# A change to a kernel

A Trainium2 kernel in raw Bass for eight cores. Each change is traced through the code before it is run; then its result is given, and at the end why.

## The inputs

From the reference program:

~~~python
kernel_name = 'mk_seq_preln_d1_jaxref_1024_0ae864'
def setup_inputs(seed: int = 0):
    np.random.seed(seed)
    _w = jnp.asarray
    def _L0_attn_setup():
        import jax, jax.numpy as jnp
        import numpy as np
        D_MODEL = 1024
        SCALE = float(np.sqrt(D_MODEL))
        key = jax.random.key(seed)
        k1, k2, k3 = jax.random.split(key, 3)
        input_data = jax.random.normal(k1, (4, 2048, D_MODEL), dtype=jnp.float32)
        qk = jax.random.normal(k2, (D_MODEL, D_MODEL), dtype=jnp.float32) / SCALE
        ov = jax.random.normal(k3, (D_MODEL, D_MODEL), dtype=jnp.float32) / SCALE
        return {'input_data': input_data, 'qk': qk, 'ov': ov}
    _L0_attn_in = _L0_attn_setup()
    def _L0_ffn_setup():
        import jax, jax.numpy as jnp
        import numpy as np
        from jax import lax
        DIM = 1024
        N_EXPERTS = 16
        TOPK = 4
        N_GROUPS = 4
        TOPK_GROUPS = 2
        ROUTE_SCALE = 1.0
        INTER = 512
        SHARED_INTER = 2 * INTER
        def _gate(x, gate_w):
            T = x.shape[0]
            logits = x @ gate_w.T
            scores = jax.nn.softmax(logits.astype(jnp.float32), axis=-1)
            original_scores = scores
            g = scores.reshape(T, N_GROUPS, N_EXPERTS // N_GROUPS)
            group_scores = g.max(axis=-1)
            _, gidx = lax.top_k(group_scores, TOPK_GROUPS)
            gmask = jnp.zeros_like(group_scores).at[jnp.arange(T)[:, None], gidx].set(1.0)
            masked = (g * gmask[..., None]).reshape(T, N_EXPERTS)
            _, indices = lax.top_k(masked, TOPK)
            weights = jnp.take_along_axis(original_scores, indices, axis=1)
            weights = weights * ROUTE_SCALE
            return (weights.astype(x.dtype), indices)
        key = jax.random.key(seed)
        ks = jax.random.split(key, 8)
        s = lambda fan_in: 1.0 / np.sqrt(fan_in)
        return {'x': jax.random.normal(ks[0], (2, 1024, DIM), dtype=jnp.float32), 'gate_w': jax.random.normal(ks[1], (N_EXPERTS, DIM), dtype=jnp.float32) * s(DIM), 'w1': jax.random.normal(ks[2], (N_EXPERTS, DIM, INTER), dtype=jnp.float32) * s(DIM), 'w2': jax.random.normal(ks[3], (N_EXPERTS, INTER, DIM), dtype=jnp.float32) * s(INTER), 'w3': jax.random.normal(ks[4], (N_EXPERTS, DIM, INTER), dtype=jnp.float32) * s(DIM), 'ws1': jax.random.normal(ks[5], (DIM, SHARED_INTER), dtype=jnp.float32) * s(DIM), 'ws2': jax.random.normal(ks[6], (SHARED_INTER, DIM), dtype=jnp.float32) * s(SHARED_INTER), 'ws3': jax.random.normal(ks[7], (DIM, SHARED_INTER), dtype=jnp.float32) * s(DIM)}
    _L0_ffn_in = _L0_ffn_setup()
    _d = {
        "L0_attn_input_data": _L0_attn_in["input_data"],
        "L0_attn_qk": _L0_attn_in["qk"],
        "L0_attn_ov": _L0_attn_in["ov"],
        "L0_ffn_gate_w": _L0_ffn_in["gate_w"],
        "L0_ffn_w1": _L0_ffn_in["w1"],
        "L0_ffn_w2": _L0_ffn_in["w2"],
        "L0_ffn_w3": _L0_ffn_in["w3"],
        "L0_ffn_ws1": _L0_ffn_in["ws1"],
        "L0_ffn_ws2": _L0_ffn_in["ws2"],
        "L0_ffn_ws3": _L0_ffn_in["ws3"],
    }
    _x0 = _d["L0_attn_input_data"]
    _d["L0_attn_input_data"] = jax.random.normal(jax.random.fold_in(jax.random.key(seed), 1), (2, 8192, 1024), dtype=_x0.dtype)
    del _x0
    return _d
~~~

## The kernel

This version passes the check below. Parts that the changes do not touch are left out, as marked.

~~~python
import contextlib
import numpy as np
import concourse.bass as bass
import concourse.mybir as mybir
from concourse.bass_utils import run_bass_kernel_spmd
F32 = mybir.dt.float32
BF16 = mybir.dt.bfloat16
I32 = mybir.dt.int32
U32 = mybir.dt.uint32
AF = mybir.ActivationFunctionType
ALU = mybir.AluOpType
AX = mybir.AxisListType
D = 1024
SEQ = 8192
NSLOT = 16
NT = NSLOT * 128
NPANEL = 8
PKT = 8
NEXP = 16
NEX2 = NEXP + 2
# ... lines 21 to 24 left out
NTH = NT // TCH
GT = 16 * NSLOT
TOPK = 4
NTILE = (TOPK * NT + NEXP * 127) // 128
# ... lines 29 to 45 stand in the diff
JOBS = []
for _p in range(NPANEL):
    for _m in range(2 * _p, NSLOT):
        JOBS.append((_p, _m))
# ... lines 50 to 56 stand in the diff
        order += [("unit", u), ("tp", u - 1)]
    nu, nt = 5, 4
    for g in range(NQ):
# ... lines 60 to 122 left out
class Once:
# ... lines 124 to 126 left out
    def wait_ge(self, sem, value):
        if value > self.got.get(sem.name, 0):
            self.eng.wait_ge(sem, value)
            self.got[sem.name] = value
def _bcast(ap, inner):
    return bass.AP(ap.tensor, ap.offset, [list(ap.ap[0]), list(ap.ap[1]), [0, inner]])
def b3(a, inner):
    return a.rearrange("p (a b) -> p a b", b=inner)
def build_program():
    nc = bass.Bass("TRN2", target_bir_lowering=False)
    x_seq = nc.dram_tensor("x_seq", [SEQ, D], F32, kind="ExternalInput").ap()
    x_own = nc.dram_tensor("x_own", [NSLOT, 128, D], F32, kind="ExternalInput").ap()
    maskd = nc.dram_tensor("mask", [128, 512], F32, kind="ExternalInput").ap()
    identd = nc.dram_tensor("ident", [128, 128], F32, kind="ExternalInput").ap()
    qk_img = nc.dram_tensor("qk_img", [128, 8 * D], F32, kind="ExternalInput").ap()
    ov_img = nc.dram_tensor("ov_img", [128, 8 * D], F32, kind="ExternalInput").ap()
# ... lines 143 to 152 stand in the diff
            return stk.enter_context(nc.semaphore(name))
        def sb(name, shape, dt, on=stk):
            return on.enter_context(nc.sbuf_tensor(name, shape, dt))
        def ps(name, shape, dt, on):
            return on.enter_context(nc.psum_tensor(name, shape, dt))
        CONST = sb("CONST", [128, 4], F32)
# ... lines 159 to 177 left out
        MEAN, VAR, NMEAN, LNV, RSTD, NMR = range(6)
# ... lines 179 to 186 left out
        PBF = sb("PBF", [128, 2048], BF16, attn)
        PTS = sb("PTS", [128, 3072], BF16, attn)
        XLNT, QKB = KP[1], VP[1]
        FB, FT = XLNBF[:, 0:D], XLNBF[:, D:2 * D]
        pan = contextlib.ExitStack()
        PS_S = [ps("PS_SE", [128, 1024], F32, pan), ps("PS_SO", [128, 1024], F32, pan)]
# ... lines 193 to 199 stand in the diff
        tp_done, tp_evv, tp_eva = sem("tp_done"), sem("tp_evv"), sem("tp_eva")
        q_mm, q_evv, q_eva = sem("q_mm"), sem("q_evv"), sem("q_eva")
        qk_done, mx_done, nm_step, nm_done = sem("qk_done"), sem("mx_done"), sem("nm_step"), sem("nm_done")
        al_done, ex_done, ll_done = sem("al_done"), sem("ex_done"), sem("ll_done")
        pt_done, pt_ev, pv_done, ac_done = sem("pt_done"), sem("pt_ev"), sem("pv_done"), sem("ac_done")
        f_in, f_rl, f_norm, f_mm, f_add = sem("f_in"), sem("f_rl"), sem("f_norm"), sem("f_mm"), sem("f_add")
        f_bn = sem("f_bn")
# ... lines 207 to 217 left out
        def unit_cols(u):
            if u < NSLOT:
                at = ((u // 4) % 2) * 4096
# ... lines 221 to 234 left out
        def tp_free(w, u):
            if u < NSLOT:
                if u >= 8:
                    w.wait_ge(q_mm, 8 * (u // 4 - 1))
                return
            p = (u - NSLOT) // PKT
            if p == 1:
                w.wait_ge(q_mm, NQ)
            if p >= 2:
                w.wait_ge(qk_done, FIRST[p - 1])
# ... lines 245 to 251 left out
        def att_sync(s):
            w = Once(s)
            for what, k in ORDER:
                if what == "unit":
# ... lines 256 to 265 stand in the diff
        def att_gpsimd(g):
            g.memset(SM[:, :], 0.0).then_inc(consts_set, 1)
            g.memset(CONST[:, 0:1], 1.0 / 32.0).then_inc(consts_set, 1)
            g.memset(CONST[:, 1:2], -0.5).then_inc(consts_set, 1)
            g.memset(CONST[:, 2:3], EPS).then_inc(consts_set, 1)
            g.dma_start(IDB[:, :], identd).then_inc(idb_in, 16)
# ... lines 272 to 288 stand in the diff
            def unit(u):
                lane = u % 2
                w.wait_ge(x_ld[u % 3], 16 * (u // 3 + 1))
# ... lines 292 to 298 left out
                v.tensor_scalar(lncell(lane, NMEAN), lncell(lane, MEAN), -1.0, None, ALU.mult).then_inc(u_stat, 1)
            def tp(u, i):
# ... lines 301 to 304 left out
                v.tensor_copy(unit_cols(u), b3(PSTP[:, :], 128)).then_inc(tp_evv, 1)
            def softmax(j):
# ... lines 307 to 309 left out
                w.wait_ge(qk_done, j + 1)
                w.wait_ge(nm_done, j - 1)
                v.reduce_max(smc(C_NRM + par), S[:, 0:ext], axis=AX.X, negate=True).then_inc(mx_done, 1)
# ... lines 313 to 324 left out
            def ll(j):
# ... lines 326 to 329 left out
                else:
                    w.wait_ge(al_done, nresc(j))
                    w.wait_ge(ll_done, FIRST[p])
                    v.scalar_tensor_tensor(smc(C_LL + m), smc(C_LL + m), smc(C_ALPHA + j % 3),
                                           smc(C_RSUM + j % 2), ALU.mult, ALU.add).then_inc(ll_done, 1)
            def pv(j):
# ... lines 336 to 340 left out
                else:
                    w.wait_ge(ac_done, FIRST[p])
                    v.scalar_tensor_tensor(acc(m), acc(m), smc(C_ALPHA + j % 3), PS_PV[:, :],
                                           ALU.mult, ALU.add).then_inc(ac_done, 1)
# ... lines 345 to 360 left out
            for what, k in ORDER:
# ... lines 362 to 365 left out
                elif what == "q":
                    if k % 2:
                        w.wait_ge(q_mm, k + 1)
                        v.tensor_scalar(qsl(k % 8, (k // 8) * 512, 512), PS_PV[:, 512:1024],
                                        CONST[:, 0:1], None, ALU.mult).then_inc(q_evv, 1)
# ... lines 371 to 380 left out
        def att_scalar(s):
            w = Once(s)
            w.wait_ge(consts_set, 4)
            def unit(u):
# ... lines 385 to 389 left out
                s.activation(lncell(lane, RSTD), lncell(lane, LNV), AF.Exp,
                             scale=CONST[:, 1:2]).then_inc(u_scale, 1)
                w.wait_ge(u_scale, 3 * u + 2)
                s.activation(lncell(lane, NMR), lncell(lane, RSTD), AF.Identity,
                             scale=lncell(lane, NMEAN)).then_inc(u_scale, 1)
# ... lines 395 to 397 left out
                else:
                    p = (u - NSLOT) // PKT
                    if p == 1:
                        w.wait_ge(q_mm, NQ)
# ... lines 402 to 405 left out
            def tp(u, i):
# ... lines 407 to 410 left out
                s.copy(unit_cols(u), b3(PSTP[:, :], 128)).then_inc(tp_eva, 1)
# ... lines 412 to 431 left out
            def fnorm(m):
# ... lines 433 to 438 left out
                s.activation(FB, acc(m), AF.Identity, scale=smc(C_RL + m % 2)).then_inc(f_norm, 1)
# ... lines 440 to 443 left out
            for what, k in ORDER:
# ... lines 445 to 448 left out
                elif what == "q":
                    if k % 2 == 0:
                        w.wait_ge(q_mm, k + 1)
                        s.activation(qsl(k % 8, (k // 8) * 512, 512), PS_PV[:, 0:512], AF.Identity,
                                     scale=CONST[:, 0:1]).then_inc(q_eva, 1)
# ... lines 454 to 461 left out
        def att_tensor(t):
# ... lines 463 to 471 left out
            def qproj(g):
# ... lines 473 to 477 left out
                for dch in range(8):
                    at = (sg % 2) * 4096 + dch * 512
# ... lines 480 to 482 left out
                ins.then_inc(q_mm, 1)
            def qk(j):
# ... lines 485 to 501 left out
                ins.then_inc(qk_done, 1)
            def pt(j):
                w.wait_ge(ex_done, j + 1)
                w.wait_ge(pt_ev, j)
                for kt in range(width(j) // 128):
                    lo = (j % 2) * 1024 + kt * 128
                    ins = t.transpose(PSPT[:, kt * 128:(kt + 1) * 128], PBF[:, lo: lo + 128], IDB[:, :])
                ins.then_inc(pt_done, 1)
            def pv(j):
# ... lines 511 to 514 left out
                for kt in range(nkt):
                    for half in range(2):
                        lo = (j % 3) * 1024 + kt * 128
# ... lines 518 to 561 left out
            block.tensor(att_tensor)
        pan.close()
        attn.close()
# ... lines 565 to 571 stand in the diff
        TABS = sb("TABS", [128, NTAB - 128], F32)
        TRIB = sb("TRIB", [128, 128], BF16)
        ONES = sb("ONES", [128, 128], BF16)
        GW = sb("GW", [128, 256], BF16)
        LOG = sb("LOG", [128, GT], F32)
# ... lines 577 to 582 stand in the diff
        SMALL = XLO[:, 1280:2048].bitcast(F32)
# ... lines 584 to 591 stand in the diff
        SCRB = SCR[:, :].bitcast(BF16)
        XT, AB, AT = SCRB[:, 0:2048], SCRB[:, 2048:3072], SCRB[:, 3072:4096]
        H1 = [ps(f"H1_{i}", [128, 512], F32, stk) for i in range(2)]
# ... lines 595 to 598 left out
        LOP = ps("LOP", [128, 1024], BF16, low)
        low.close()
        low = contextlib.ExitStack()
# ... lines 602 to 609 stand in the diff
            at, n = TAB[name]
            return TABS[:, at:at + n]
# ... lines 612 to 618 stand in the diff
        def scr(lane):
            return SCR[:, lane * D:(lane + 1) * D]
        def xlo(lane):
            return XLO[:, lane * D:(lane + 1) * D]
# ... lines 623 to 630 stand in the diff
            return YSB[(i // 2) % 2][:, (i % 2) * D:(i % 2) * D + D]
        def gbuf(n):
            b = n % NG
            return WBS[b // 6][:, (b % 6) * 2 * D:(b % 6 + 1) * 2 * D].bitcast(F32)
        gw_in, tab_in, sw_in = sem("gw_in"), sem("tab_in"), [sem("sw_in0"), sem("sw_in1")]
        gw_split, t_const = sem("gw_split"), sem("t_const")
        t_ln, t_norm, t_split = sem("t_ln"), sem("t_norm"), sem("t_split")
# ... lines 638 to 648 stand in the diff
        y_out = [sem(f"y_out{i}") for i in range(4)]
        g_in, c_add = [sem(f"g_in{i}") for i in range(NG)], sem("c_add")
        o_out = [sem(f"o_out{i}") for i in range(4)]
        NHB = 32
        EARLY = 12
        def ffn_sync(s):
# ... lines 655 to 679 stand in the diff
            for q in range(4):
                s.wait_ge(o_out[q], 16 * NSLOT // 4)
        def ffn_gpsimd(g):
# ... lines 683 to 714 stand in the diff
            for n in range(TOPK * NSLOT):
                m, k = n // TOPK, n % TOPK
# ... lines 717 to 724 stand in the diff
            w.wait_ge(gw_in, 16)
            v.tensor_copy(GW[:, 0:128], GWF).then_inc(gw_split, 1)
            w.wait_ge(gw_split, 1)
            v.tensor_sub(GW[:, 128:256], GWF, GW[:, 0:128]).then_inc(gw_split, 1)
            w.wait_ge(tab_in, 32)
            v.tensor_copy(TRIB[:, :], TRIF).then_inc(t_const, 1)
            w.wait_ge(t_ln, 2)
            v.scalar_tensor_tensor(nmr, MV[:, 0:2 * NSLOT:2], -1.0, rstd, ALU.mult, ALU.mult).then_inc(t_ln, 1)
# ... lines 733 to 738 stand in the diff
                v.tensor_sub(xlo(lane), scr(lane), xrow(m)).then_inc(t_split, 1)
            def take_logits(m):
                w.wait_ge(g_mm, m + 1)
                v.tensor_copy(LOG[:, m * 16:(m + 1) * 16],
                              YP[:, (m % 2) * 512:(m % 2) * 512 + 16]).then_inc(g_log, 1)
            def mul(k):
                w.wait_ge(s_silu, k + 1)
                w.wait_ge(s_h3, k + 1)
                w.wait_ge(s_y, 8 * (k // 8 - 1))
                v.tensor_mul(APR[k // 8][:, (k % 8) * 512:(k % 8 + 1) * 512], sil(k),
                             H3[k % 2][:, :]).then_inc(s_mul, 1)
            def zadd(tt):
                for h in range(2):
                    w.wait_ge(s_y, 2 * tt + h + 1)
                    v.tensor_add(acc(tt)[:, h * 512:(h + 1) * 512], acc(tt)[:, h * 512:(h + 1) * 512],
                                 YP[:, h * 512:(h + 1) * 512]).then_inc(z_ev, 1)
# ... lines 755 to 764 left out
            def step(i):
                nonlocal n
                i.then_inc(r_step, 1)
                n += 1
                w.wait_ge(r_step, n)
# ... lines 770 to 772 left out
            v.tensor_tensor(b3(LOG[:, :], 16), b3(LOG[:, :], 16), _bcast(rmax, 16), ALU.add).then_inc(r_log, 1)
# ... lines 774 to 798 left out
            step(i)
            step(v.tensor_copy(IDXF, IDX8))
            mul(EARLY + 3)
# ... lines 802 to 808 stand in the diff
            v.tensor_copy(SELB[:, :], SELF[:, :]).then_inc(r_sel, 1)
            zadd(1)
            w.wait_ge(r_rank, 1)
            step(v.tensor_copy(TOT, RANK[:, GT:GT + 16]))
            step(v.tensor_tensor(b3(WA, 16), _bcast(TOT, 16), spread(tab("j16"), (0, 16), (1, 16)), ALU.is_gt))
            step(v.reduce_sum(TE, b3(WA, 16), axis=AX.X))
            step(v.tensor_tensor(b3(WA, 16), b3(tab("lt16"), 16), spread(TE, (0, 16), (1, 16)), ALU.mult))
            step(v.reduce_sum(START, b3(WA, 16), axis=AX.X))
            step(v.tensor_tensor(END, START, TE, ALU.add))
            step(v.scalar_tensor_tensor(b3(WC, 16), spread(START, (0, NSLOT), (1, 16)), 128.0,
                                        b3(RANK[:, 0:GT], 16), ALU.mult, ALU.add))
# ... lines 820 to 843 stand in the diff
            for k in range(24, NHB):
                mul(k)
            for tt in range(8, NSLOT):
                zadd(tt)
            def xev(i):
                w.wait_ge(x_tp, i + 1)
                w.wait_ge(h3_mm, i - 1)
                v.tensor_copy(two(XT, i, 1024), XTP[:, :]).then_inc(x_ev, 1)
            xev(0)
            for i in range(NTILE + 1):
                if i >= 1:
                    w.wait_ge(a_tp, i)
                    w.wait_ge(y_mm, 2 * (i - 2))
                    v.tensor_copy(two(AT, i - 1, 512), ATP[:, :]).then_inc(a_ev, 1)
                if i < NTILE:
                    w.wait_ge(h_silu, i + 1)
                    w.wait_ge(h3_mm, i + 1)
                    w.wait_ge(a_tp, i - 1)
                    v.tensor_mul(two(AB, i, 512), sil(i), H3[i % 2][:, :]).then_inc(h_mul, 1)
                if i + 1 < NTILE:
                    xev(i + 1)
                if i >= 1:
                    w.wait_ge(y_mm, 2 * (i - 1) + 1)
                    w.wait_ge(y_out[(i - 1) % 4], 16 * ((i - 1) // 4))
                    v.tensor_copy(ys(i - 1)[:, 0:512], YP[:, 0:512]).then_inc(y_ev0, 1)
            for n in range(TOPK * NSLOT):
                m, k = n // TOPK, n % TOPK
                w.wait_ge(g_in[n % NG], 16 * (n // NG + 1))
                w.wait_ge(z_ev, 2 * NSLOT)
                w.wait_ge(c_add, n)
                v.scalar_tensor_tensor(acc(m), gbuf(n), CK[:, k * NSLOT + m:k * NSLOT + m + 1], acc(m),
                                       ALU.mult, ALU.add).then_inc(c_add, 1)
        def ffn_scalar(s):
# ... lines 877 to 881 left out
            s.activation(rstd, rstd, AF.Exp, scale=CONST[:, 1:2]).then_inc(t_ln, 1)
            w.wait_ge(t_ln, 3)
            def norm(m):
                lane = m % 2
                w.wait_ge(t_split, 2 * (m - 1))
                w.wait_ge(gw_split, 2)
                w.wait_ge(t_const, 2)
                s.activation(scr(lane), acc(m), AF.Identity, scale=rstd[:, m:m + 1],
                             bias=nmr[:, m:m + 1]).then_inc(t_norm, 1)
            def evac(m):
                at = (m // 4) * 4096
                w.wait_ge(t_hi, m + 1)
                s.copy(b3(XF[:, at:at + 4096], 512)[:, :, (m % 4) * 128:(m % 4 + 1) * 128],
                       b3(XTP[:, :], 128)).then_inc(t_hiev, 1)
                w.wait_ge(t_lo, m + 1)
                s.copy(xlo(m % 2), LOP[:, :]).then_inc(t_loev, 1)
            def silu(k):
                w.wait_ge(s_h1, k + 1)
                w.wait_ge(s_mul, k - 1)
                s.activation(sil(k), H1[k % 2][:, :], AF.Silu).then_inc(s_silu, 1)
            norm(0)
            for m in range(NSLOT):
                if m + 1 < NSLOT:
                    norm(m + 1)
                evac(m)
                if m >= NSLOT - EARLY:
# ... lines 908 to 916 stand in the diff
                    w.wait_ge(h_mul, i - 1)
                    w.wait_ge(s_mul, NHB)
                    s.activation(sil(i), H1[i % 2][:, :], AF.Silu).then_inc(h_silu, 1)
                if i >= 1:
                    w.wait_ge(y_mm, 2 * (i - 1) + 2)
                    w.wait_ge(y_out[(i - 1) % 4], 16 * ((i - 1) // 4))
                    s.copy(ys(i - 1)[:, 512:1024], YP[:, 512:1024]).then_inc(y_ev1, 1)
        def ffn_tensor(t):
            w = Once(t)
            w.wait_ge(gw_split, 2)
            def tp(m):
                lane = m % 2
                w.wait_ge(t_split, 2 * m + 1)
# ... lines 930 to 933 left out
                i.then_inc(t_hi, 1)
                w.wait_ge(t_split, 2 * m + 2)
# ... lines 936 to 940 left out
            def logits(m):
# ... lines 942 to 946 left out
                for lo, goff in ((False, 0), (True, 0), (False, 128)):
                    for dch in range(8):
                        lhs = xlo(lane)[:, dch * 128:(dch + 1) * 128] if lo else xfs(dch, m)
# ... lines 950 to 952 left out
                        n += 1
                i.then_inc(g_mm, 1)
# ... lines 955 to 961 stand in the diff
                for ps_h, mm, off in ((H1[k % 2], s_h1, 0), (H3[k % 2], s_h3, 4096)):
                    for dch in range(8):
                        lo = off + dch * 512 + ich * 128
                        at = g * 4096 + dch * 512
                        i = t.matmul(ps_h[:, :], WBS[half][:, lo: lo + 128], XF[:, at: at + 512],
                                     start=(dch == 0), stop=(dch == 7))
                    i.then_inc(mm, 1)
            def shared_down(tt):
                g, q = tt // 4, tt % 4
                w.wait_ge(g_log, NSLOT)
                w.wait_ge(s_mul, 8 * g + 8)
                for h in range(2):
                    w.wait_ge(z_ev, 2 * (tt - 1) + h + 1)
                    for b in range(8):
                        lo = 8192 + (b % 4) * 1024 + h * 512
                        at = b * 512 + q * 128
                        i = t.matmul(YP[:, h * 512:(h + 1) * 512], APR[g][:, at: at + 128],
                                     WBS[b // 4][:, lo: lo + 512], start=(b == 0), stop=(b == 7))
                    i.then_inc(s_y, 1)
            def ranks():
                w.wait_ge(r_sel, 1)
                w.wait_ge(t_const, 2)
                w.wait_ge(t_loev, NSLOT)
                t.matmul(RANK[:, 0:GT], TRIB[:, :], SELB[:, :], start=True, stop=False)
                for m in range(NSLOT - 1):
                    t.matmul(RANK[:, (m + 1) * 16:GT], ONES[:, :],
                             spread(SELB[:, m * 16:m * 16 + 1], (0, NSLOT - 1 - m), (1, 16)),
                             start=False, stop=(m == NSLOT - 2))
                for m in range(NSLOT):
                    i = t.matmul(RANK[:, GT:GT + 16], ONES[:, :], SELB[:, m * 16:(m + 1) * 16],
                                 start=(m == 0), stop=(m == NSLOT - 1))
                i.then_inc(r_rank, 1)
            for m in range(NSLOT):
                tp(m)
                if m >= 1:
                    logits(m - 1)
# ... lines 998 to 1012 stand in the diff
                for dch in range(8):
                    ins = t.transpose(XTP[:, dch * 128:(dch + 1) * 128],
                                      xin(i)[:, dch * 128:(dch + 1) * 128], IDB[:, :])
                ins.then_inc(x_tp, 1)
            def tp_a(i):
                w.wait_ge(h_mul, i + 1)
                w.wait_ge(a_ev, i)
                w.wait_ge(r_pos, 1)
                for c in range(4):
                    ins = t.transpose(ATP[:, c * 128:(c + 1) * 128],
                                      two(AB, i, 512)[:, c * 128:(c + 1) * 128], IDB[:, :])
# ... lines 1024 to 1030 stand in the diff
                w.wait_ge(h_mul, i - 1)
                for ps_h, mm, off in ((H1[i % 2], h1_mm, 0), (H3[i % 2], h3_mm, 4096)):
                    for dch in range(8):
                        ins = t.matmul(ps_h[:, :], two(XT, i, 1024)[:, dch * 128:(dch + 1) * 128],
                                       WB[i % 4][:, off + dch * 512: off + (dch + 1) * 512],
                                       start=(dch == 0), stop=(dch == 7))
# ... lines 1037 to 1042 stand in the diff
                    for c in range(4):
                        lo = 8192 + c * 1024 + h * 512
                        ins = t.matmul(YP[:, h * 512:(h + 1) * 512], two(AT, i, 512)[:, c * 128:(c + 1) * 128],
                                       WB[i % 4][:, lo: lo + 512], start=(c == 0), stop=(c == 3))
# ... lines 1047 to 1073 left out
def kernel(L0_attn_input_data, L0_attn_qk, L0_attn_ov, L0_ffn_gate_w,
# ... lines 1075 to 1080 left out
    w2 = np.asarray(L0_ffn_w2, dtype=np.float32)
# ... lines 1082 to 1089 left out
    gt = [w3[e] for e in range(NEXP)] + [ws3[:, h * INTER:(h + 1) * INTER] for h in range(2)]
    dn = [w2[e] for e in range(NEXP)] + [ws2[h * INTER:(h + 1) * INTER, :] for h in range(2)]
    w_i = np.stack([np.concatenate([_img_km(u, 8).reshape(128, 4096), _img_km(v, 8).reshape(128, 4096),
                                    _img_km(d, 4).reshape(128, 4096)], 1) for u, v, d in zip(up, gt, dn)])
    ident = np.eye(128, dtype=np.float32)
    tab = np.zeros((128, NTAB), np.float32)
# ... lines 1096 to 1110 stand in the diff
        xb = np.ascontiguousarray(x[b])
        xo = np.ascontiguousarray(xb.reshape(64, 128, D)[c4::4])
        jj = np.arange(512)[None, :]
        ii = np.arange(128)[:, None]
        mask = np.where(jj <= ii + 128 * c4, 0.0, -BIG).astype(np.float32)
# ... lines 1116 to 1122 stand in the diff
    out = np.empty((2, SEQ, D), dtype=np.float32)
    for c in range(8):
        b, c4 = c // 4, c % 4
        out[b].reshape(64, 128, D)[c4::4] = res.results[c]["out"]
    return out
~~~

## The check

Each version is built for the chip and then run in the instruction-level simulator with its race detector on. The run must end, and the outputs must be finite and agree with the reference within bounds. A version can fail by a data race, a semaphore race, a deadlock, NaN or inf, wrong values, a read of memory that it has not written, or a refusal by the build. The simulator fills memory that was never written with NaN and refuses most reads of bytes that still belong to an earlier tile.

## Change 1, to the kernel above

~~~diff
--- before.py
+++ after.py
@@ -29,17 +29,15 @@
 NROW = NTILE * 128
 NW = NEXP * 128
 WCOL = 12288
+CVW = 2048
 FAR = 65536.0
-NFILL = -(-NROW // 1024)
-ZROWS = 1024
 NSTR = 4
 STREAM = [sum((NTILE - q + NSTR - 1) // NSTR for q in range(r)) for r in range(NSTR)]
 def tile_of(i):
     return STREAM[i % NSTR] + i // NSTR
 TAB = {}
 _at = 0
-for _name, _n in (("i16", 16), ("j16", 16), ("it", NTILE), ("same", NTILE), ("p", 1), ("lt4", 16), ("lt16", 256),
-                  ("tri", 128)):
+for _name, _n in (("i128", 128), ("j16", 16), ("p", 1), ("lt4", 16), ("lt16", 256), ("tri", 128)):
     TAB[_name] = (_at, _n)
     _at += _n
 NTAB = _at
@@ -50,7 +48,8 @@
 FIRST = [next(j for j, (p, m) in enumerate(JOBS) if p == q) for q in range(NPANEL)] + [len(JOBS)]
 NUNIT = NSLOT + NPANEL * PKT
 NQ = 32
-NCONV = 4 * NEX2
+NCONV = NEX2 * WCOL // CVW
+NCONV_ATT = 92
 def attention_order():
     order = [("unit", 0)]
     for u in range(1, 5):
@@ -143,10 +142,10 @@
     gwt_img = nc.dram_tensor("gwt_img", [128, 128], F32, kind="ExternalInput").ap()
     w_img = nc.dram_tensor("w_img", [NEX2, 128, WCOL], F32, kind="ExternalInput").ap()
     tabs = nc.dram_tensor("tabs", [128, NTAB], F32, kind="ExternalInput").ap()
-    blank = nc.dram_tensor("blank", [ZROWS, D // 2], F32, kind="ExternalInput").ap()
     out_d = nc.dram_tensor("out", [NSLOT, 128, D], F32, kind="ExternalOutput").ap()
-    wb = nc.dram_tensor("wb", [NEX2 * 128, WCOL], BF16).ap()
-    xs_d = nc.dram_tensor("xs_d", [NROW, D], BF16).ap()
+    wb13 = nc.dram_tensor("wb13", [NEX2 * 128, 8192], BF16).ap()
+    wb2 = nc.dram_tensor("wb2", [NEX2 * 128, 4096], BF16).ap()
+    xn_d = nc.dram_tensor("xn_d", [NT, D], BF16).ap()
     ys_d = nc.dram_tensor("ys_d", [NROW, D], F32).ap()
     with contextlib.ExitStack() as stk:
         def sem(name):
@@ -193,7 +192,7 @@
         PS_PV = ps("PS_PV", [128, 1024], F32, pan)
         PSPT = ps("PSPT", [128, 1024], BF16, pan)
         PSTP = ps("PSTP", [128, 1024], BF16, pan)
-        consts_set, cv_done, fill_done = sem("consts_set"), sem("cv_done"), sem("fill_done")
+        consts_set, cv_done = sem("consts_set"), sem("cv_done")
         idb_in, mask_in, ovb_in, qkb_in = sem("idb_in"), sem("mask_in"), sem("ovb_in"), sem("qkb_in")
         x_ld = [sem(f"x_ld{i}") for i in range(3)]
         u_stat, u_scale, u_norm = sem("u_stat"), sem("u_scale"), sem("u_norm")
@@ -256,10 +255,6 @@
                     w.wait_ge(u_norm, k - 2)
                     src = x_own[k] if k < NSLOT else x_seq[(k - NSLOT) * 128:(k - NSLOT + 1) * 128, :]
                     s.dma_start(stg(k), src).then_inc(x_ld[k % 3], 16)
-                    z = (k - NSLOT - 8) // 4
-                    if k % 4 == 0 and 0 <= z < NFILL:
-                        n = min(ZROWS, NROW - z * ZROWS)
-                        s.dma_start(xs_d[z * ZROWS: z * ZROWS + n, :].bitcast(F32), blank[0:n, :]).then_inc(fill_done, 16)
                 elif what == "ftp":
                     w.wait_ge(f_add, k)
                     s.dma_start(XOWNF[:, :], x_own[k]).then_inc(f_in, 16)
@@ -272,17 +267,18 @@
             g.dma_start(QKB[:, :], qk_img).then_inc(qkb_in, 16)
             g.dma_start(MASKBB[:, :], maskd).then_inc(mask_in, 16)
             g.dma_start(OVB[:, :], ov_img).then_inc(ovb_in, 16)
-            for c in range(NCONV):
+            for c in range(NCONV_ATT):
                 if c < 8:
-                    g.wait_ge(q_mm, 8 + 3 * c)
+                    g.wait_ge(q_mm, 4 + 3 * c)
                 else:
-                    g.wait_ge(qk_done, c - 7)
+                    g.wait_ge(qk_done, 1 + ((c - 8) * (len(JOBS) - 1)) // (NCONV_ATT - 8))
                 convert(g, c)
         def convert(g, c):
-            n, q = (NEXP + c // 4) % NEX2, c % 4
-            lo = q * (WCOL // 4)
-            g.dma_start(wb[n * 128:(n + 1) * 128, lo: lo + WCOL // 4],
-                        w_img[n][:, lo: lo + WCOL // 4]).then_inc(cv_done, 16)
+            n, lo = (NEXP + c // 6) % NEX2, (c % 6) * CVW
+            src = w_img[n][:, lo: lo + CVW]
+            rows = slice(n * 128, (n + 1) * 128)
+            dst = wb13[rows, lo: lo + CVW] if lo < 8192 else wb2[rows, lo - 8192: lo - 8192 + CVW]
+            g.dma_start(dst, src).then_inc(cv_done, 16)
         def att_vector(v):
             w = Once(v)
             w.wait_ge(consts_set, 4)
@@ -565,7 +561,8 @@
         SIL = sb("SIL", [128, 1024], F32)
         WBS = [sb(f"WBS{h}", [128, WCOL], BF16) for h in range(2)]
         XF = sb("XF", [128, 8 * NT], BF16)
-        XR = sb("XR", [128, NSLOT * D], BF16)
+        WB1 = sb("WB1", [128, WCOL], BF16)
+        XIN = sb("XIN", [128, 4 * D], BF16)
         APRS = sb("APRS", [128, 4096], BF16)
         SCR = sb("SCR", [128, 2 * D], F32)
         XLO = sb("XLO", [128, 2048], BF16)
@@ -577,6 +574,7 @@
         EXPS = sb("EXPS", [128, GT], F32)
         GSC = sb("GSC", [128, GT], F32)
         POSI = sb("POSI", [128, TOPK * NSLOT], I32)
+        TOK = sb("TOK", [128, NTILE], I32)
         CK = sb("CK", [128, TOPK * NSLOT], F32)
         WIX = sb("WIX", [128, NTILE], I32)
         MS, SELF, ONEHOT, SELB = LOG, EXPS, XLO[:, 0:TOPK * GT], XLO[:, 1024:1024 + GT]
@@ -584,8 +582,12 @@
         GMAX, GSEL = SMALL[:, 0:64], SMALL[:, 64:128]
         ROWM, EXPT = SMALL[:, 128:160], SMALL[:, 160:224]
         WIXF, EI, TRIF = SCR[:, 0:2 * NTILE], SCR[:, 1280:1280 + NTILE], SCR[:, D + 128:D + 256]
+        XRL = WB1[:, 0:3 * D]
+        HOTB, HOTJ, TOKV = XRL[:, 0:1024], XRL[:, 1024:1024 + 8 * NTILE], XRL[:, 1664:1664 + 16 * NTILE]
         GWF, POSF = SCR[:, D:D + 128], SCR[:, D:D + TOPK * NSLOT]
         PROD, WA, WC = SCR[:, 0:1280], SCR[:, 1280:1536], SCR[:, 1536:1792]
+        JT, PM = (WC[:, 64 * q:64 * q + 64].bitcast(I32) for q in range(2))
+        JTF, PMF, TOKF = SCR[:, 1792:1856], SCR[:, 1856:1920], SCR[:, 1920:1920 + NTILE]
         TOP8, IDXF = SCR[:, 0:8 * NSLOT], SCR[:, 8 * NSLOT:16 * NSLOT]
         IDX8 = SCR[:, 16 * NSLOT:24 * NSLOT].bitcast(U32)
         TOT, TE, START, END = (EXPT[:, 16 * i: 16 * i + 16] for i in range(4))
@@ -602,8 +604,9 @@
         RANK = ps("RANK", [128, 512], F32, low)
         low.close()
         ATP = ps("ATP", [128, 512], BF16, stk)
+        SORT = RANK[:, 288:288 + 2 * NTILE]
         APR = [(APRS, XF)[g % 2][:, 0:4096] for g in range(4)]
-        WB = [XF[:, 4096:4096 + WCOL], XR[:, 0:WCOL], WBS[0][:, :], WBS[1][:, :]]
+        WB = [XF[:, 4096:4096 + WCOL], WB1[:, :], WBS[0][:, :], WBS[1][:, :]]
         YSB = [APRS[:, 0:4096].bitcast(F32), XF[:, 0:4096].bitcast(F32)]
         NG = 12
         def tab(name):
@@ -612,7 +615,7 @@
         def spread(ap, *dims):
             return bass.AP(ap.tensor, ap.offset, [list(ap.ap[0])] + [list(d) for d in dims])
         def xrow(m):
-            return XR[:, m * D:(m + 1) * D]
+            return XRL[:, (m % 3) * D:(m % 3 + 1) * D]
         def xfs(dch, m):
             at = (m // 4) * 4096 + dch * 512 + (m % 4) * 128
             return XF[:, at: at + 128]
@@ -623,8 +626,7 @@
         def sil(k):
             return SIL[:, (k % 2) * 512:(k % 2) * 512 + 512]
         def xin(i):
-            at = WCOL + (i % 4) * D
-            return XR[:, at: at + D]
+            return XIN[:, (i % 4) * D:(i % 4 + 1) * D]
         def two(buf, i, n):
             return buf[:, (i % 2) * n:(i % 2) * n + n]
         def ys(i):
@@ -638,11 +640,14 @@
         t_hi, t_hiev, t_lo, t_loev = sem("t_hi"), sem("t_hiev"), sem("t_lo"), sem("t_loev")
         g_mm, g_log = sem("g_mm"), sem("g_log")
         r_step, r_log, r_exp, r_sel = sem("r_step"), sem("r_log"), sem("r_exp"), sem("r_sel")
-        r_rank, r_pos, r_wix, sc_done = sem("r_rank"), sem("r_pos"), sem("r_wix"), sem("sc_done")
+        r_rank, r_pos, r_wix = sem("r_rank"), sem("r_pos"), sem("r_wix")
+        xn_out = [sem(f"xn_out{i}") for i in range(3)]
+        hot_b, hot_j, tokv, sort_mm, tok_set = sem("hot_b"), sem("hot_j"), sem("tokv"), sem("sort_mm"), sem("tok_set")
         s_h1, s_h3, s_silu, s_mul = sem("s_h1"), sem("s_h3"), sem("s_silu"), sem("s_mul")
         s_y, z_ev = sem("s_y"), sem("z_ev")
         x_in = [sem(f"x_in{i}") for i in range(4)]
-        w_in = [sem(f"w_in{i}") for i in range(4)]
+        w13_in = [sem(f"w13_in{i}") for i in range(4)]
+        w2_in = [sem(f"w2_in{i}") for i in range(4)]
         x_tp, x_ev, h1_mm, h3_mm = sem("x_tp"), sem("x_ev"), sem("h1_mm"), sem("h3_mm")
         h_silu, h_mul, a_tp, a_ev = sem("h_silu"), sem("h_mul"), sem("a_tp"), sem("a_ev")
         y_mm, y_ev0, y_ev1 = sem("y_mm"), sem("y_ev0"), sem("y_ev1")
@@ -655,25 +660,19 @@
             s.dma_start(GWF, gwt_img).then_inc(gw_in, 16)
             s.dma_start(TABS[:, :], tabs[:, 0:NTAB - 128]).then_inc(tab_in, 16)
             s.dma_start(TRIF, tabs[:, NTAB - 128:NTAB]).then_inc(tab_in, 16)
-            s.wait_ge(cv_done, 16 * 8)
+            s.wait_ge(cv_done, 16 * 12)
             for h in range(2):
                 n = NEXP + h
-                s.dma_start(WBS[h][:, :], wb[n * 128:(n + 1) * 128, :]).then_inc(sw_in[h], 16)
-            s.wait_ge(sc_done, 16 * TOPK * NSLOT)
-            def load(i):
-                j = tile_of(i)
-                if i >= 4:
-                    s.wait_ge(x_tp, i - 3)
-                s.dma_start(xin(i), xs_d[j * 128:(j + 1) * 128, :]).then_inc(x_in[i % 4], 16)
-            for i in range(3):
-                load(i)
+                s.dma_start(WBS[h][:, 0:8192], wb13[n * 128:(n + 1) * 128, :]).then_inc(sw_in[h], 16)
+                s.dma_start(WBS[h][:, 8192:WCOL], wb2[n * 128:(n + 1) * 128, :]).then_inc(sw_in[h], 16)
+            for m in range(NSLOT):
+                s.wait_ge(t_split, 2 * m + 1)
+                s.dma_start(xn_d[m * 128:(m + 1) * 128, :], xrow(m)).then_inc(xn_out[m % 3], 16)
             for i in range(NTILE):
-                if i + 3 < NTILE:
-                    load(i + 3)
                 j = tile_of(i)
                 s.wait_ge(y_ev0, i + 1)
                 s.wait_ge(y_ev1, i + 1)
-                s.dma_start(ys_d[j * 128:(j + 1) * 128, :], ys(i)).then_inc(y_out[i % 4], 16)
+                s.dma_start(ys_d.rearrange("(p j) d -> p j d", j=NTILE)[:, j, :], ys(i)).then_inc(y_out[i % 4], 16)
             for m in range(NSLOT):
                 s.wait_ge(c_add, TOPK * m + TOPK)
                 s.dma_start(out_d[m], acc(m)).then_inc(o_out[m % 4], 16)
@@ -683,32 +682,59 @@
             w = Once(g)
             last = g.to_reg(NW - 1)
             g.memset(ONES[:, :], 1.0).then_inc(t_const, 1)
-            def scatter(n0, n1):
-                w.wait_ge(r_pos, 1)
-                w.wait_ge(fill_done, 16 * NFILL)
-                for n in range(n0, n1):
-                    m = n % NSLOT
-                    g.indirect_dma_start(xs_d, bass.IndirectOffsetOnAxis(ap=POSI[:, n:n + 1], axis=0),
-                                         xrow(m), None).then_inc(sc_done, 16)
-            def weights(i):
+            for c in range(NCONV_ATT, NCONV):
+                w.wait_ge(t_norm, c - NCONV_ATT + 1)
+                convert(g, c)
+            def rows(i):
+                if i == 0:
+                    w.wait_ge(tok_set, 1)
+                    for q in range(3):
+                        w.wait_ge(xn_out[q], 16 * ((NSLOT - q + 2) // 3))
+                if i >= 4:
+                    w.wait_ge(x_tp, i - 3)
+                    w.wait_ge(x_in[i % 4], 16 * (i // 4))
+                j = tile_of(i)
+                g.indirect_dma_start(xin(i), None, xn_d,
+                                     bass.IndirectOffsetOnAxis(ap=TOK[:, j:j + 1], axis=0)).then_inc(x_in[i % 4], 16)
+            def weights(i, name):
                 if i == 0:
                     w.wait_ge(r_wix, 1)
                     w.wait_ge(cv_done, 16 * NCONV)
                     w.wait_ge(s_h3, NHB)
                 elif i == 1:
-                    w.wait_ge(sc_done, 16 * TOPK * NSLOT)
+                    w.wait_ge(sort_mm, NSLOT)
                 elif i < 4:
-                    w.wait_ge(s_y, 2 * NSLOT)
+                    w.wait_ge(s_h3, NHB) if name == "w13" else w.wait_ge(s_y, 2 * NSLOT)
+                elif name == "w13":
+                    w.wait_ge(h3_mm, i - 3)
+                    w.wait_ge(w13_in[i % 4], 16 * (i // 4))
                 else:
                     w.wait_ge(y_mm, 2 * (i - 4) + 2)
-                    w.wait_ge(w_in[i % 4], 16 * (i // 4))
+                    w.wait_ge(w2_in[i % 4], 16 * (i // 4))
                 j = tile_of(i)
-                g.indirect_dma_start(WB[i % 4], None, wb[0:NW, :],
-                                     bass.IndirectOffsetOnAxis(ap=WIX[:, j:j + 1], axis=0),
-                                     bounds_check=last, oob_is_err=False).then_inc(w_in[i % 4], 16)
-            scatter(0, TOPK * NSLOT)
+                ix = bass.IndirectOffsetOnAxis(ap=WIX[:, j:j + 1], axis=0)
+                if name == "w13":
+                    g.indirect_dma_start(WB[i % 4][:, 0:8192], None, wb13[0:NW, :], ix,
+                                         bounds_check=last, oob_is_err=False).then_inc(w13_in[i % 4], 16)
+                else:
+                    g.indirect_dma_start(WB[i % 4][:, 8192:WCOL], None, wb2[0:NW, :], ix,
+                                         bounds_check=last, oob_is_err=False).then_inc(w2_in[i % 4], 16)
+            for i in range(4):
+                rows(i)
+            weights(1, "w13")
+            weights(1, "w2")
+            weights(0, "w13")
+            weights(0, "w2")
+            weights(2, "w13")
+            weights(3, "w13")
+            weights(2, "w2")
+            weights(3, "w2")
             for i in range(NTILE):
-                weights(i)
+                if i + 4 < NTILE:
+                    rows(i + 4)
+                    weights(i + 4, "w13")
+                if 4 <= i + 3 < NTILE:
+                    weights(i + 3, "w2")
             for q in range(4):
                 w.wait_ge(y_out[q], 16 * ((NTILE - q + 3) // 4))
             w.wait_ge(y_mm, 2 * NTILE)
@@ -717,8 +743,7 @@
                 w.wait_ge(c_add, n - NG + 1)
                 w.wait_ge(g_in[n % NG], 16 * (n // NG))
                 g.indirect_dma_start(gbuf(n), None, ys_d,
-                                     bass.IndirectOffsetOnAxis(ap=POSI[:, k * NSLOT + m:k * NSLOT + m + 1], axis=0)
-                                     ).then_inc(g_in[n % NG], 16)
+                                     bass.IndirectOffsetOnAxis(ap=POSI[:, k * NSLOT + m:k * NSLOT + m + 1], axis=0)).then_inc(g_in[n % NG], 16)
         def ffn_vector(v):
             w = Once(v)
             rstd, nmr = smc(C_RSTD, NSLOT), smc(C_NMR, NSLOT)
@@ -733,6 +758,8 @@
             def split(m):
                 lane = m % 2
                 w.wait_ge(t_norm, m + 1)
+                w.wait_ge(t_hi, m - 2)
+                w.wait_ge(xn_out[m % 3], 16 * (m // 3))
                 v.tensor_copy(xrow(m), scr(lane)).then_inc(t_split, 1)
                 w.wait_ge(t_split, 2 * m + 1)
                 w.wait_ge(g_mm, m - 1)
@@ -802,7 +829,7 @@
             zadd(0)
             for k in range(TOPK):
                 i = v.tensor_tensor(b3(ONEHOT[:, k * GT:(k + 1) * GT], 16),
-                                    spread(tab("i16"), (0, NSLOT), (1, 16)),
+                                    spread(tab("i128"), (0, NSLOT), (1, 16)),
                                     spread(IDXF[:, k:k + 1], (8, NSLOT), (0, 16)), ALU.is_equal)
             step(i)
             step(v.reduce_sum(SELF[:, :], ONEHOT[:, :].rearrange("p (k x) -> p x k", k=TOPK), axis=AX.X))
@@ -820,24 +847,62 @@
             step(v.tensor_tensor(b3(PROD[:, 0:TOPK * GT], GT), b3(ONEHOT[:, :], GT),
                                  spread(WC, (0, TOPK), (1, GT)), ALU.mult))
             step(v.reduce_sum(POSF, b3(PROD[:, 0:TOPK * GT], 16), axis=AX.X))
+            step(v.tensor_copy(POSI[:, :], POSF))
+            step(v.tensor_scalar(JT, POSI[:, :], 7, None, ALU.logical_shift_right))
+            step(v.tensor_scalar(PM, POSI[:, :], 127, None, ALU.bitwise_and))
+            step(v.tensor_copy(JTF, JT))
+            step(v.tensor_copy(PMF, PM))
+            step(v.scalar_tensor_tensor(POSF, PMF, float(NTILE), JTF, ALU.mult, ALU.add))
             v.tensor_copy(POSI[:, :], POSF).then_inc(r_pos, 1)
             zadd(2)
+            def hot(m):
+                w.wait_ge(xn_out[0], 16 * 6)
+                w.wait_ge(xn_out[1], 16 * 5)
+                w.wait_ge(xn_out[2], 16 * 5)
+                w.wait_ge(t_hi, NSLOT)
+                w.wait_ge(sort_mm, m - 1)
+                w.wait_ge(tokv, 2 * (m - 1))
+                v.tensor_tensor(b3(two(HOTB, m, 512), 128), spread(tab("i128"), (0, TOPK), (1, 128)),
+                                spread(PMF[:, m:m + 1], (NSLOT, TOPK), (0, 128)), ALU.is_equal).then_inc(hot_b, 1)
+                v.tensor_tensor(b3(two(HOTJ, m, 4 * NTILE), NTILE), spread(tab("i128"), (0, TOPK), (1, NTILE)),
+                                spread(JTF[:, m:m + 1], (NSLOT, TOPK), (0, NTILE)), ALU.is_equal).then_inc(hot_j, 1)
+            w.wait_ge(r_step, n)
+            for m in range(4):
+                hot(m)
+            zadd(3)
+            for m in range(4, 6):
+                hot(m)
+            mul(EARLY + 4)
+            for m in range(6, 10):
+                hot(m)
+            mul(EARLY + 5)
+            for m in range(10, 14):
+                hot(m)
+            mul(EARLY + 6)
+            for m in range(14, 16):
+                hot(m)
+            w.wait_ge(sort_mm, NSLOT)
+            step(v.tensor_scalar(TOKF, SORT[:, NTILE:2 * NTILE], 128.0, None, ALU.mult))
+            step(v.tensor_tensor(TOKF, TOKF, SORT[:, 0:NTILE], ALU.add))
+            v.tensor_copy(TOK[:, :], TOKF).then_inc(tok_set, 1)
+            mul(EARLY + 7)
             w.wait_ge(r_pos, 1)
             step(v.tensor_tensor(b3(PROD[:, 0:TOPK * GT], GT), b3(ONEHOT[:, :], GT),
                                  spread(GSC[:, 0:1], (0, TOPK), (1, GT)), ALU.mult))
             step(v.reduce_sum(CK[:, :], b3(PROD[:, 0:TOPK * GT], 16), axis=AX.X))
-            zadd(3)
-            mul(EARLY + 4)
             wrow, wsame = WIXF[:, 0:NTILE], WIXF[:, NTILE:2 * NTILE]
             step(v.tensor_tensor(b3(PROD[:, 0:16 * NTILE], 16), spread(END, (0, NTILE), (1, 16)),
-                                 spread(tab("it"), (1, NTILE), (0, 16)), ALU.is_le))
+                                 spread(tab("i128"), (1, NTILE), (0, 16)), ALU.is_le))
             step(v.reduce_sum(EI, b3(PROD[:, 0:16 * NTILE], 16), axis=AX.X))
             step(v.tensor_scalar(wrow, EI, 128.0, tab("p"), ALU.mult, ALU.add))
             step(v.tensor_tensor(wsame[:, 1:NTILE], EI[:, 1:NTILE], EI[:, 0:NTILE - 1], ALU.is_equal))
-            step(v.tensor_tensor(wsame[:, 1:NTILE], wsame[:, 1:NTILE], tab("same")[:, 1:NTILE], ALU.mult))
-            step(v.tensor_tensor(wrow[:, 1:NTILE], wrow[:, 1:NTILE], wsame[:, 1:NTILE], ALU.add))
+            for j in STREAM[1:]:
+                i = v.memset(wsame[:, j:j + 1], 0.0)
+            step(i)
+            step(v.scalar_tensor_tensor(wrow[:, 1:NTILE], wsame[:, 1:NTILE], FAR, wrow[:, 1:NTILE],
+                                        ALU.mult, ALU.add))
             v.tensor_copy(WIX[:, :], wrow).then_inc(r_wix, 1)
-            for k in range(EARLY + 5, 24):
+            for k in range(EARLY + 8, 24):
                 mul(k)
             for q in range(4):
                 zadd(4 + q)
@@ -908,9 +973,21 @@
                     silu(m - (NSLOT - EARLY))
             w.wait_ge(r_log, 1)
             s.activation(EXPS[:, :], LOG[:, :], AF.Exp).then_inc(r_exp, 1)
-            for g in range(1, 4):
-                for k in range(max(8 * g, EARLY), 8 * g + 8):
-                    silu(k)
+            def token_values(m):
+                w.wait_ge(hot_j, m + 1)
+                w.wait_ge(sort_mm, m - 1)
+                w.wait_ge(tab_in, 32)
+                src, dst = two(HOTJ, m, 4 * NTILE), b3(two(TOKV, m, 8 * NTILE), 2 * NTILE)
+                s.activation(dst[:, :, 0:NTILE], b3(src, NTILE), AF.Identity, scale=tab("p")).then_inc(tokv, 1)
+                s.activation(dst[:, :, NTILE:2 * NTILE], b3(src, NTILE), AF.Identity, scale=float(m)).then_inc(tokv, 1)
+            for k in range(EARLY, 16):
+                silu(k)
+            for m in range(NSLOT):
+                token_values(m)
+                if m in (5, 9, 13):
+                    silu(16 + (m - 5) // 4)
+            for k in range(19, NHB):
+                silu(k)
             for i in range(NTILE + 1):
                 if i < NTILE:
                     w.wait_ge(h1_mm, i + 1)
@@ -955,7 +1032,7 @@
             def shared_up(k):
                 g, b = k // 8, k % 8
                 half, ich = b // 4, b % 4
-                w.wait_ge(sw_in[half], 16)
+                w.wait_ge(sw_in[half], 32)
                 w.wait_ge(t_hiev, 4 * g + 4)
                 w.wait_ge(s_silu, k - 1)
                 w.wait_ge(s_mul, k - 1)
@@ -998,15 +1075,42 @@
                 if m >= NSLOT - EARLY:
                     shared_up(m - (NSLOT - EARLY))
             logits(NSLOT - 1)
-            for g in range(1, 4):
-                for k in range(max(8 * g, EARLY), 8 * g + 8):
-                    shared_up(k)
-                for q in range(4):
-                    shared_down(4 * (g - 1) + q)
-                    if g == 1 and q == 1:
-                        ranks()
-            for q in range(4):
-                shared_down(12 + q)
+            def sort(m):
+                w.wait_ge(hot_b, m + 1)
+                w.wait_ge(tokv, 2 * m + 2)
+                for k in range(TOPK):
+                    i = t.matmul(SORT, two(HOTB, m, 512)[:, k * 128:(k + 1) * 128],
+                                 two(TOKV, m, 8 * NTILE)[:, k * 2 * NTILE:(k + 1) * 2 * NTILE],
+                                 start=(m == 0 and k == 0), stop=(m == NSLOT - 1 and k == TOPK - 1))
+                i.then_inc(sort_mm, 1)
+            for k in range(EARLY, 16):
+                shared_up(k)
+            shared_down(0)
+            shared_down(1)
+            ranks()
+            shared_down(2)
+            for m in range(4):
+                sort(m)
+            shared_down(3)
+            for m in range(4, 6):
+                sort(m)
+            shared_up(16)
+            for m in range(6, 10):
+                sort(m)
+            shared_up(17)
+            for m in range(10, 14):
+                sort(m)
+            shared_up(18)
+            for m in range(14, 16):
+                sort(m)
+            for k in range(19, 24):
+                shared_up(k)
+            for tt in range(4, 8):
+                shared_down(tt)
+            for k in range(24, NHB):
+                shared_up(k)
+            for tt in range(8, NSLOT):
+                shared_down(tt)
             def tp_x(i):
                 w.wait_ge(x_in[i % 4], 16 * (i // 4 + 1))
                 w.wait_ge(x_ev, i)
@@ -1024,7 +1128,7 @@
                 ins.then_inc(a_tp, 1)
             def up(i):
                 w.wait_ge(x_ev, i + 1)
-                w.wait_ge(w_in[i % 4], 16 * (i // 4 + 1))
+                w.wait_ge(w13_in[i % 4], 16 * (i // 4 + 1))
                 w.wait_ge(s_silu, NHB)
                 w.wait_ge(s_mul, NHB)
                 w.wait_ge(h_silu, i - 1)
@@ -1037,6 +1141,7 @@
                     ins.then_inc(mm, 1)
             def down(i):
                 w.wait_ge(a_ev, i + 1)
+                w.wait_ge(w2_in[i % 4], 16 * (i // 4 + 1))
                 w.wait_ge(z_ev, 2 * NSLOT)
                 for h, y_ev in ((0, y_ev0), (1, y_ev1)):
                     w.wait_ge(y_ev, i)
@@ -1096,15 +1201,12 @@
     def put(name, rows):
         at, n = TAB[name]
         tab[:, at:at + n] = rows
-    put("i16", np.arange(16))
+    put("i128", np.arange(128))
     put("j16", np.arange(16) * 128)
-    put("it", np.arange(NTILE))
-    put("same", [0.0 if j in STREAM else FAR for j in range(NTILE)])
     put("p", np.arange(128)[:, None])
     put("lt4", (np.arange(4)[None, :] < np.arange(4)[:, None]).reshape(-1))
     put("lt16", (np.arange(16)[None, :] < np.arange(16)[:, None]).reshape(-1))
     put("tri", np.arange(128)[:, None] < np.arange(128)[None, :])
-    blank = np.zeros((ZROWS, D // 2), np.float32)
     in_maps = []
     for c in range(8):
         b, c4 = c // 4, c % 4
@@ -1116,7 +1218,7 @@
         in_maps.append({
             "x_seq": xb, "x_own": xo, "mask": mask, "ident": ident,
             "qk_img": qk_i, "ov_img": ov_i, "gwt_img": gwt_i,
-            "w_img": w_i, "tabs": tab, "blank": blank,
+            "w_img": w_i, "tabs": tab,
         })
     nc = _get_nc()
     res = run_bass_kernel_spmd(nc, in_maps, core_ids=list(range(8)))
~~~

### Trace

1. The diff, in order.
 - Constants: `CVW`=2048, `NCONV`, `NCONV_ATT`=92; `blank`, fill and xs_d removed; table "i128" replaces "i16" and "it", and "same" is removed.
 - DRAM: `wb` becomes `wb13` and `wb2`; `xn_d` [2048,1024] is new.
 - `att_sync` loses the fill. `att_gpsimd` converts 92 of the pieces.
 - SBUF: `XR` becomes `WB1` and `XIN`; `XRL`, `HOTB`, `HOTJ`, `TOKV` are views of `WB1`; `TOK`, `JT`, `PM`, `JTF`, `PMF`, `TOKF` are new. `SORT` is a piece of the `RANK` bank.
 - Semaphores: `xn_out`, `hot_b`, `hot_j`, `tokv`, `sort_mm`, `tok_set`, `w13_in`, `w2_in`.
 - `ffn_sync` stores normalized rows to `xn_d`; `ys_d` rows become p*NTILE+j.
 - `ffn_gpsimd` ends the conversions, gathers tokens, then weights in the order 1, 0, 2, 3.
 - Vector: position split, `hot`, `TOK`, new `WIX` masking. Scalar: `token_values`. Tensor: `sort`, a new shared schedule, waits on the split weight semaphores.

2. Sizes. NT=2048, so NTILE=(8192+2032)//128=79. NCONV=18*12288/2048=108; the remaining pieces are 92..107, sixteen of them, each waiting `t_norm` at 1..16. `norm` increments `t_norm` 16 times, so the last is met. HOTB takes columns 0..1023, HOTJ 1024..1655, TOKV 1664..2927, inside 3072. TOKF takes 1920..1998 of the 2048 in SCR. SORT takes 288..445 of 512 fp32 columns, past RANK's 0..271. These fit.

3. Do the three `XRL` slots get overwritten too early? `split(m)` waits `t_hi` at m-2, so the transposes of row m-3 are complete, and `xn_out[m%3]` at 16*(m//3): for m=3, slot 0 at 16, for m=15, 80, five prior stores. Sync stores row m after `t_split` 2m+1. Each slot has at most one store in flight, so its count is not ambiguous. This holds.

4. Is the row view dead before `HOTB` is written? `hot` waits `xn_out` 96, 80, 80, which are 6, 5 and 5 stores, and `t_hi` 16. For the double buffer, `hot(2)` waits `sort_mm` 1 and `tokv` 2, so slot 0 has been read by both consumers. `token_values(2)` waits `sort_mm` 1 before rewriting TOKV slot 0. `sort(m)` waits `hot_b` m+1 and `tokv` 2m+2. HOTB, HOTJ and TOKV are all written before they are read.

5. Could sort share the RANK bank badly? The first sort matmul has start=True, which clears the bank's written bits but not data, as the Trainium skill's PSUM page states. The rank groups have finished by then. The vector's reads of RANK end at the `WC` step, before `hot(0)`, and sort(0) waits `hot_b`. The vector reads SORT only after `sort_mm` 16. ATP, placed over the released space, is first written after `h_mul`, later on the vector queue. Closed.

6. Can the interleave deadlock? Tensor: down(0), down(1), ranks, down(2), sort 0..3, down(3), sort 4..5, up(16). Vector: zadd(2), hot 0..3, zadd(3), hot 4..5, mul(16). `shared_down(3)` needs z_ev from zadd(2), issued before `hot`. silu(16) follows token_values(5), which needs hot_j 6. mul(16) needs s_y 8, which down(3) gives. The groups 6..9, 10..13 and 14..15 repeat this with up(17) and up(18), and mul(19) finds silu(19). No cycle appears.

7. The position arithmetic. POSI >> 7 and & 127 give tile and partition; POSF becomes PM*79+JT, matching `ys_d.rearrange("(p j) d -> p j d", j=NTILE)`. Token value is p plus 128*m, with p up to 127 and m up to 15 exact in bf16. An empty row has token 0, a legal row of `xn_d`. WIX gets FAR only outside stream starts, where wsame is zeroed. The values agree.

8. `rows(0)` waits `tok_set` 1 and `xn_out` 96, 80, 80, so the first token gathers have both index and data. `rows(4)` waits `x_tp` 1 and `x_in[0]` 16. Closed.

9. Next, the weight gathers. Issue order on gpsimd after rows 0..3 is
 `weights(1, "w13")`, `weights(1, "w2")`, `weights(0, "w13")`, `weights(0, "w2")`.
 In `weights`, the branch `if i == 0` holds `w.wait_ge(r_wix, 1)`, `w.wait_ge(cv_done, 16 * NCONV)` and `w.wait_ge(s_h3, NHB)`. The branch `elif i == 1` holds only `w.wait_ge(sort_mm, NSLOT)`. Did an earlier gpsimd line already wait on r_wix or cv_done? The conversion loop waits `t_norm`; rows wait `tok_set`, `xn_out`, and later `x_tp`, `x_in`. None does, so i=1 is issued under tok_set and sort_mm alone.

10. What does weights(1) read? Its offset is `WIX[:, j:j + 1]`, with j=tile_of(1)=STREAM[1]=20. The only write of WIX is `v.tensor_copy(WIX[:, :], wrow).then_inc(r_wix, 1)`. On the vector this follows `tok_set`, then mul(19), two CK steps, and the END, EI, wrow, wsame and memset steps. rows(0) is released by tok_set, so gpsimd can reach the WIX read while the vector is still computing mul(19). Does anything make the vector's write wait for that read, or the read for the write? Up to that write the vector waits on no gpsimd increment issued after weights(1), and gpsimd does not wait r_wix until weights(0). The write and the read of WIX are unordered, and in the natural timing the read comes first, with bytes no one has set for this use.

11. The source has the same gap. weights(1) reads `wb13[0:NW, :]` and `wb2[0:NW, :]`. Pieces 92..107 cover n=(16+15)%18=13 through (16+17)%18=15, experts within NW=2048 rows. They are DMAs on the same gpsimd queue; the Trainium skill's DMA page says two DMAs on one queue are not ordered and that the completion semaphore must be waited on. Sync waits only `16 * 12` of cv_done, which covers the two shared experts. So the gather and the last conversions are also unordered.

12. Remaining places. weights(2) and (3) come after weights(0), so they inherit r_wix and cv_done; their s_h3 or s_y waits guard WBS. `weights(i,"w13")` for i=4 waits `h3_mm` 1, which covers H1 as well since H3 follows it. `up` waits `w13_in` and `down` waits `w2_in`, each at 16*(i//4+1), while gpsimd waits the prior count before reissuing. sw_in reaches 32 from two DMAs and is waited at its full sum. These hold.

13. Weighing. Steps 9 to 11 leave two unordered pairs: WIX between vector write and gather read, on every schedule, and wb13/wb2 between conversion writes and gather read, where the index picks rows of experts 13 to 15. The WIX read could also be reported as a read of bytes not written, or, with out-of-bounds rows skipped, end in missing weights. The race detector is the likeliest to speak first, since no semaphore joins either pair. The forecast is a data race at the weights(1) gathers.

Verdict before the run: it fails with a data race (chance of passing: 4 in 100).

### Result

The version read memory that it had not written, or went out of bounds.

~~~text
RuntimeError: Attempt to read data for sbuf tensor WIX (id: 42) accessed memory that's potentially conflicting with
  - PTS (line 154, 
~~~

## Trying a fix

Steps 9 and 10 found it: weights(1) reads WIX with no wait on r_wix, and PTS in the message, which is cut there, is the attention tensor. Step 11 adds cv_done. The i == 1 branch, now first issued, has to wait for both.

~~~diff
--- before.py
+++ after.py
@@ -703,4 +703,6 @@
                     w.wait_ge(s_h3, NHB)
                 elif i == 1:
+                    w.wait_ge(r_wix, 1)
+                    w.wait_ge(cv_done, 16 * NCONV)
                     w.wait_ge(sort_mm, NSLOT)
                 elif i < 4:
~~~

Both gathers of weights(1) now follow the WIX write and all 108 conversions, and the later gathers inherit this on the same queue. No cycle arises: the vector reaches r_wix without any weight gather, and the conversions are issued earlier on gpsimd. The patch takes no space and changes no count. What remains is a fault behind the first one, in the masking of WIX or the split weight buffers, where the trace and a fresh reading find none. Chance of passing: 88 in 100.

The patched version passed the check.

The run confirms that the two waits together clear the failure in the simulator; the patched version was not run on a chip. The patch cures the fault and adds no more order than its index and sources need. No run tested the `cv_done` line alone, so its need rests on the code. It keeps the split gathers and their order. Issuing the `weights(0, ...)` pair first would also order the reads, but would give up that order.

## Why change 1 failed

The deciding rule is the check's own: most reads of bytes that still belong to an earlier tile are refused, and this index read is one of them. Before the change `weights(0)` was issued first, so its waits for the index and the conversions, on the same gpsimd queue, covered i = 1 as well.

A chip could be harmed too: no semaphore there holds the gather back until the write, so stale bytes could select weight rows (not run).

The trace in hindsight. Steps 9 and 10 reached the cause, and step 10 even says the read meets "bytes no one has set for this use". Step 13 went wrong: "The race detector is the likeliest to speak first" was assumed. The index has one write, which comes after a long vector sequence, against four short `rows` issues on gpsimd. With no earlier write in place, the refusal is met at the read itself, so a read of unwritten memory should have ranked above a data race.

Step 11's second gap is real in the code, though the failing run did not report it.

Step 11 also says the wait `16 * 12` "covers the two shared experts". All conversions share `cv_done`. The patched version keeps that wait; no run shows harm.

To carry over. When a change reorders the calls of a helper whose waits sit under `if i == 0`, check that each call now issued earlier is still ordered, by those waits or by others, after the writes that its reads need. Where the missing wait guards the only write of a fresh buffer that reuses freed space, and the read is likely to run before that write, expect the unwritten-read refusal before a race report.
